# A change to a kernel

A Trainium2 kernel in raw Bass. Each change is traced through the code before it is run; then its result is given, and at the end why.

## The inputs

From the reference program:

~~~python
kernel_name = 'mk_gnn_preln_d4_gnn_r8_44f73b'
~~~

The reference program's inputs, by name, type and shape:

~~~text
x: float32 [5000, 128]
src: int32 [80000]
dst: int32 [80000]
edge_attr_32: float32 [80000, 32]
edge_type_8: int32 [80000]
edge_weight: float32 [80000]
L0_gnn_W: float32 [128, 128]
L0_gnn_W_edge: float32 [32, 128]
L0_gnn_att_src: float32 [128]
L0_gnn_att_dst: float32 [128]
L0_gnn_att_edge: float32 [128]
L0_gnn_bias: float32 [128]
L1_gnn_weight: float32 [128, 128]
L1_gnn_bias: float32 [128]
L2_gnn_W_l1: float32 [256, 128]
L2_gnn_b_l1: float32 [256]
L2_gnn_W_r1: float32 [256, 128]
L2_gnn_W_l2: float32 [256, 256]
L2_gnn_b_l2: float32 [256]
L2_gnn_W_r2: float32 [256, 256]
L2_gnn_W_l3: float32 [128, 256]
L2_gnn_b_l3: float32 [128]
L2_gnn_W_r3: float32 [128, 256]
L2_gnn_W_proj: float32 [128, 256]
L3_gnn_W1: float32 [8, 128, 256]
L3_gnn_root1: float32 [128, 256]
L3_gnn_b1: float32 [256]
L3_gnn_W2: float32 [8, 256, 256]
L3_gnn_root2: float32 [256, 256]
L3_gnn_b2: float32 [256]
L3_gnn_W3: float32 [8, 256, 128]
L3_gnn_root3: float32 [256, 128]
L3_gnn_b3: float32 [128]
~~~

## The kernel

This version passes the check below. Parts that the changes do not touch are left out, as marked.

~~~python
from contextlib import ExitStack
import concourse.bass as bass
from concourse import mybir
from concourse.alu_op_type import AluOpType as ALU
F32, I32, BF16, F16 = mybir.dt.float32, mybir.dt.int32, mybir.dt.bfloat16, mybir.dt.float16
ACT = mybir.ActivationFunctionType
AX = mybir.AxisListType.X
P = 128
N, D, HID = 5000, 128, 256
EDGES, EDIM, RELS = 80000, 32, 8
T = EDGES // P
RQ, RB = 125, 5
BLOCKS = -(-N // P)
NP = BLOCKS * P
# ... lines 15 to 18 left out
TP = 640
LO = 40
ROW = 640
# ... lines 22 to 25 left out
BATCH = 16
# ... lines 27 to 30 left out
QUAD = 4
QWIN = 64
# ... lines 33 to 56 left out
def build(nc, a, out):
    ctx = ExitStack()
    with ctx:
# ... lines 60 to 62 left out
        def sem(name):
            if name not in made:
                made[name] = ctx.enter_context(nc.semaphore(name))
            return made[name]
        X = sb("X", [P, NP])
        ACC_A = sb("ACC_A", [P, 2, NP])
        ACC_B = sb("ACC_B", [P, 2, NP])
        MULTI = sb("MULTI", [P, NP])
        SCR = sb("SCR", [P, 6144])
# ... lines 72 to 75 left out
        WGT = sb("WGT", [P, TP])
# ... lines 77 to 83 left out
        QSEL = sb("QSEL", [P, 4, QUAD, QWIN])
        unit_at = sb("unit_at", [1, 2 * UNITS], I32)
        many = sb("many", [1, 1], I32)
        ones_h = sb("ones_h", [P, P], BF16)
        ident_h = sb("ident_h", [P, P], BF16)
        zeros = sb("zeros", [P, D])
        ident = sb("ident", [P, P])
        ones = sb("ones", [P, P])
# ... lines 92 to 108 left out
        small = sb("small", [P, 3 * BATCH])
# ... lines 110 to 121 left out
        before = sb("before", [P, P])
        watt = sb("watt", [P, 2])
        PS = ctx.enter_context(nc.psum_tensor("PS", [P, 8, 512], F32))
# ... lines 125 to 145 left out
        part_in = SCR[:, 4096:4608].rearrange("p (u c n) -> p u c n", u=2, c=2)
# ... lines 147 to 153 left out
        flatA = ACC_A[:, :, :].rearrange("p c n -> p (c n)")
        flatB = ACC_B[:, :, :].rearrange("p c n -> p (c n)")
# ... lines 156 to 167 left out
        def long_row(at, n=ROW):
            return flatA[0:RQ, at:at + n]
# ... lines 170 to 175 stand in the diff
        row_lo, row_rest, row_below = (flatB[0:RQ, 8192 + k * ROW:8192 + (k + 1) * ROW] for k in range(3))
        logit_part = SCR[:, 4800:4800 + 3 * LO // 2].bitcast(BF16)[0:HI, :].rearrange("p (k l) -> p k l", k=3)
# ... lines 178 to 180 left out
        node_rows = flatA[0:2, 0:NP]
# ... lines 182 to 184 left out
        src_col = SCR[:, 2560:3200]
# ... lines 186 to 189 left out
        digit, digit_low = (MULTI[:, k * TP:k * TP + T] for k in (2, 3))
        rel_row = MULTI[0:RQ, 4 * TP:5 * TP].rearrange("q (b j) -> q b j", b=RB)
# ... lines 192 to 198 stand in the diff
        OFFS = flatB[:, 1280:1280 + SPANS]
        iota_pairs = flatB[:, 1600:1920].bitcast(F16)
# ... lines 201 to 208 left out
        unit_sum = flatB[0:1, 9984:9985]
        unit_whole = FIRST_TILE[:, 0:SPANS]
# ... lines 211 to 217 stand in the diff
        X_h = X[:, :].bitcast(BF16)
        ring_h = ring_flat[:, 0:2560].bitcast(BF16)
        wide = [v.bitcast(BF16).rearrange("p (b f) -> p b f", f=HID) for v in (flatB[:, 0:NP], flatB[:, NP:2 * NP], ACC_A[:, 1, :])]
# ... lines 221 to 233 left out
        PAIR_IN = ACC_A[:, 0, :].bitcast(F16).rearrange("p (u s c) -> p u s c", u=2, s=PER_BLOCK)
# ... lines 235 to 240 left out
        run_back, chosen_back, node = EWT[0:RQ, 0:ROW], REL[0:RQ, 0:ROW], WGT[0:RQ, 0:ROW]
# ... lines 242 to 251 left out
        adst_d = dram("adst_d", (NP,))
        adst_windows = dram("adst_windows", (NP - NEAR + 1, NEAR))
        tab = [dram("tab_l0", (NP, D)), dram("tab_l1", (NP, D)), dram("tab_l2a", (NP, D)),
               dram("tab_l2b", (NP, HID)), dram("tab_l2c", (NP, D)), dram("tab_l3a", (NP * RELS, HID)),
               dram("tab_l3b", (NP * RELS, HID)), dram("tab_l3c", (NP * RELS, D))]
        x_d = [dram(f"x_{n}", (NP, D)) for n in ("in", "l0", "l1", "l2", "l2r")]
        part_d = [dram(f"part_{n}", (NP + P, D)) for n in range(HALF)]
# ... lines 259 to 271 stand in the diff
            for u in range(2):
                body(0, u)
            with eng.Fori(1, GROUPS // 2) as i:
# ... lines 275 to 299 left out
        def block_cols(v, b):
            return v[:, bass.ds(b * P, P)]
# ... lines 302 to 329 left out
        def rounds(eng):
            eng.wait_ge(sem("handed"), HANDED["spans_known"])
            return eng.value_load(spans[0:1, 0:1], min_val=1, max_val=NP // WIN + 2)
        def near_rounds(eng):
            eng.wait_ge(sem("handed"), HANDED["spans_known"])
            return eng.value_load(spans[0:1, 3:4], min_val=1, max_val=NP // NEAR + 2)
        def unit_total(eng):
            eng.wait_ge(sem("handed"), HANDED["units_known"])
# ... lines 338 to 340 left out
        def windows(eng, regs, first, width=WIN):
            eng.load(regs, first)
            return [eng.snap(r, min_val=0, max_val=NP - width) for r in regs]
# ... lines 344 to 352 stand in the diff
        TABLES = {5: (1, 4), 6: (2, 4), 7: (2, 2)}
        HOTS_OF = {0: 0, 5: 1, 6: 2, 7: 3}
# ... lines 355 to 369 left out
        def _(sp):
# ... lines 371 to 410 left out
            sp.wait_ge(sem("handed"), HANDED["base_made"])
# ... lines 412 to 417 left out
            sp.wait_ge(sem("handed"), HANDED["hi_made"])
# ... lines 419 to 470 left out
            sp.wait_ge(sem("handed"), HANDED["wgt_made"])
# ... lines 472 to 488 left out
            sp.wait_ge(sem("handed"), HANDED["src_col"])
# ... lines 490 to 521 left out
            def parts(g):
                if g >= 2:
                    sp.wait_ge(sem("parts_added"), (g - 1) * HALF)
                for n in range(HALF):
                    sp.dma_start(parts_in[:, g % 2, n, :].rearrange("p (b f) -> p b f", f=D),
                                 part_d[n][0:NP, :].rearrange("(p b) f -> p b f", p=P)[:, g * 4:(g + 1) * 4, :]).then_inc(sem(f"parts_in{g % 2}"), 16)
# ... lines 528 to 602 left out
            def store_first(b):
                sp.wait_ge(sem("first_out"), 4 * (b + 1))
                sp.dma_start(tab[5].rearrange("(n h) f -> n (h f)", n=NP)[b * P:(b + 1) * P, :], unit_rows[:, b % 2, :]).then_inc(sem(f"table_out{b % 2}"), 16)
# ... lines 606 to 649 left out
        def _(pool):
            pool.memset(X[:, (BLOCKS - 1) * P:NP], 0.0).then_inc(sem("x_padded"), 1)
# ... lines 652 to 655 left out
            pool.memset(ident[:, :], 0.0).then_inc(sem("ident0"), 1)
            spare_rows = spare[:, :]
            for v, pat, mul in ((iotaW[:, :], [[1, WIN]], 0), (iotaL[:, :], [[1, QWIN]], 0),
                                (iotaR[:, :], [[1, RELS]], 0), (part[:, :], [[0, 1]], 1), (spare_rows, [[0, 1]], 1), (minus_part[:, :], [[0, 1]], -1)):
                pool.iota(v, pat, base=NP if v is spare_rows else 0, channel_multiplier=mul, allow_small_or_imprecise_dtypes=True).then_inc(sem("const"), 1)
            pool.memset(ones[:, :], 1.0).then_inc(sem("const"), 1)
# ... lines 662 to 668 left out
            pool.wait_ge(sem("handed"), HANDED["vrow_made"])
            for c in range(RB):
                v = ea[c % 2].rearrange("p (j f) -> p j f", f=EDIM)
                pool.wait_ge(sem(f"ea_loaded{c % 2}"), 16 * (c // 2 + 1))
                pool.tensor_tensor(v, v, vrow[0:RQ, :].unsqueeze(1).to_broadcast([RQ, P, EDIM]), ALU.mult).then_inc(sem("ea_weighted"), 1)
# ... lines 674 to 687 left out
            def gather(p):
# ... lines 689 to 695 left out
                if p == 5:
                    pool.wait_ge(sem("handed"), HANDED["key_made"])
# ... lines 698 to 752 left out
        def _(act):
# ... lines 754 to 756 left out
            act.wait_ge(sem("handed"), HANDED["watt_made"])
            nc.scalar.copy(vB[:, :], small[0:EDIM, 0:1].to_broadcast([EDIM, P])).then_inc(sem("vB_made"), 1)
# ... lines 759 to 771 left out
            def span_out(n, at, v, stored):
                act.wait_ge(sem("span_mm"), n + 3)
                act.wait_ge(sem(f"span_stored{v}"), stored * 16 + 16)
                nc.scalar.copy(SPAN_OUT[:, v, :].rearrange("p (h c) -> p h c", h=2), PS[:, 6:8, 0:SPAN_COLS // 2]).then_inc(sem("span_out"), 1)
# ... lines 776 to 801 left out
            def block_turned(n, u):
                act.wait_ge(sem("h_turned"), n + 1)
                nc.scalar.copy(part_hid[:, u, 0, :], PS[:, 5, 2 * P:3 * P]).then_inc(sem("ht_made"), 1)
# ... lines 805 to 810 left out
            def unit_rows_out(p, m, k, b, u, r):
# ... lines 812 to 815 left out
                nc.scalar.copy(unit_rows[:, u, m * 512:(m + 1) * 512], PS[:, 6 + m % 2, :]).then_inc(sem("unit_outd" if m % 2 else "unit_outa"), 1)
            def l0(i, u):
                g = 2 * i + u
                act.wait_ge(sem("ln0_mm"), g + 1)
                nc.scalar.copy(node_rows[:, bass.ds(g * GN, GN)], PS[0:2, u, :]).then_inc(sem("asrow_done"), 1)
# ... lines 821 to 831 left out
            def hot(i, s):
                act.wait_ge(sem("hot_abs"), 3 * i + s // 2 + 1)
                nc.scalar.activation(hot_hi[:, s, :], hot_hi[:, s, :], ACT.Relu, bias=ones[0:HI, 0:1], scale=-1.0).then_inc(sem("hot_made"), 1)
            def hots(i):
                distance(i, 0)
                distance(i, 2)
                hot(i, 0)
                distance(i, 4)
                hot(i, 2)
                hot(i, 4)
            act.wait_ge(sem("const"), 10)
            act.wait_ge(sem("handed"), HANDED["quads_rel"])
# ... lines 844 to 847 left out
            act.wait_ge(sem("handed"), HANDED["exp_in"])
            nc.scalar.activation(alpha, alpha, ACT.Exp).then_inc(sem("exp_out"), 1)
            act.wait_ge(sem("zero_made"), 1)
# ... lines 851 to 857 stand in the diff
                    norm_block(nth_block(act, km, k, b, 0), u)
                if j == 11:
                    block_turned(nth_block(act, km, k, b, 0), u)
                if j == 13:
                    act.wait_ge(sem("rows_mm"), nth_block(act, km, k, b, 0) + 1)
                    act.wait_ge(sem(f"tab_out{u}"), nth_pair(act, km, k, r, 0) + 16)
                    nc.scalar.copy(part_out[:, u, 0:D], PS[:, 5, 0:D]).then_inc(sem("rows_out"), 1)
            dense_steps(0, l1_dense)
            with act.Fori(0, km) as k:
                def spread_copy(q):
                    act.wait_ge(sem("b_mm"), k * HALVES + q + 1)
                    nc.scalar.copy(spread_flat, windows_out[0:WIN, :]).then_inc(sem("b_ready"), 1)
                def rows_copy(q, h):
                    act.wait_ge(sem("msg_mm"), k * HALVES + q + 2)
                    nc.scalar.copy(ring[:, h * HALF:(h + 1) * HALF, 0:D], rows_out.rearrange("p (s f) -> p s f", f=D)).then_inc(sem("msg_out"), 1)
# ... lines 873 to 903 left out
            with act.Fori(0, nu) as j:
                act.wait_ge(sem("span_mm"), km * SPANS + j + 3)
                act.wait_ge(sem("unit_stored"), j * 16 + 16)
                nc.scalar.copy(SPAN_OUT[:, 0, :].rearrange("p (h c) -> p h c", h=2), PS[:, 6:8, 0:SPAN_COLS // 2]).then_inc(sem("span_out"), 1)
# ... lines 908 to 911 left out
            for g in range(GROUPS):
# ... lines 913 to 922 left out
                nc.scalar.copy(group_part(0, g), stage[:, u, 0, :]).then_inc(sem("rows_h"), 1)
            def sum_units(conv):
                width = CONVS[conv][0]
                with act.Fori(0, nu) as j:
                    act.wait_ge(sem("unit_mm"), nu * conv + j + 2)
                    act.wait_ge(sem("unit_taken"), nu * conv + j + 1)
                    nc.scalar.copy(unit_out[:, 0:width, :], PS[:, 2, 0:width * SPAN].rearrange("p (c d) -> p c d", c=width)).then_inc(sem("unit_sum"), 1)
# ... lines 930 to 942 left out
            def first_part(conv, b):
                act.wait_ge(sem("rows"), conv * BLOCKS + b + 1)
                dst, width = (wide[0][:, b, :], HID) if conv == 0 else (rows_part(0, b), D)
                nc.scalar.copy(dst, PS[:, 6 + b % 2, 0:width]).then_inc(sem("first_part"), 1)
# ... lines 947 to 952 left out
            for b in range(BLOCKS + 2):
                if b < BLOCKS:
# ... lines 955 to 958 left out
                    nc.scalar.copy(own[:, b % 2, :, :], PS[:, b % 2, HID:2 * HID].rearrange("p (c n) -> p c n", c=2)).then_inc(sem("own"), 1)
# ... lines 960 to 972 left out
            def first_turned(b):
# ... lines 974 to 977 left out
                nc.scalar.copy(part_hid[:, u, 0, :], PS[:, 4, 0:P]).then_inc(sem("first_part"), 1)
            def first_units(b):
# ... lines 980 to 984 left out
                for m in range(4):
# ... lines 986 to 988 left out
                    nc.scalar.copy(unit_rows[:, u, m * 512:(m + 1) * 512], PS[:, 6 + m % 2, :]).then_inc(sem("first_out"), 1)
# ... lines 990 to 998 left out
            def hidden(p, acc, k, b, u, added):
                act.wait_ge(sem("psum_free"), added)
                nc.scalar.activation(part_hid[:, u, :, :], block_cols2(acc, b), ACT.Relu).then_inc(sem("hid_made"), 1)
# ... lines 1002 to 1017 left out
            def e8_dense(j, k, b, u, r, added):
                if j == 0:
                    act.wait_ge(sem("psum_free"), added)
                    act.wait_ge(sem("e8_tr"), nth_block(act, km, k, b, 0) + 1)
                    nc.scalar.copy(part_in[:, u, 0, :], block_cols(ACC_B[:, 0, :], b)).then_inc(sem("hid_made"), 1)
            dense_steps(7, e8_dense)
        @block.vector
        def _(dve):
# ... lines 1026 to 1049 left out
            vec.memset(REL[:, :], -1.0).then_inc(sem("cleared"), 1)
            vec.memset(TYP[:, :], 0.0).then_inc(sem("cleared"), 1)
            vec.memset(SRC[:, T:TP], 0).then_inc(sem("cleared"), 1)
# ... lines 1053 to 1059 stand in the diff
            vec.tensor_copy(dst_f, dst_r).then_inc(sem("dst_f"), 1)
            vec.tensor_copy(src_f, src_r).then_inc(sem("rows_made"), 1)
            vec.tensor_copy(typ_f, typ_r).then_inc(sem("rows_made"), 1)
# ... lines 1063 to 1069 left out
            digits(src_row, long_row(8 * ROW).bitcast(I32), row_lo, row_rest, row_below)
            vec.tensor_tensor(hi_b.rearrange("q b j -> q (b j)"), row_lo, row_below, ALU.subtract).then_inc(sem("handed"), 1)
            dve.wait_ge(sem("dst_f"), 1)
            vec.tensor_reduce(high_f, dst_f, AX, ALU.max).then_inc(sem("dst_f"), 1)
            vec.tensor_reduce(base_f, dst_f, AX, ALU.min).then_inc(sem("handed"), 1)
            dve.wait_ge(sem("handed"), HANDED["base_made"])
# ... lines 1076 to 1082 stand in the diff
                vec.tensor_copy(by_row(v)[:, 4, :], PS[:, 2 * n + 1, 0:RQ]).then_inc(sem("cols_done"), 1)
            link(vec.tensor_copy(rel_row, rel_f))
            link(vec.tensor_copy(tiles_from[0:RQ, :], base_f))
            link(vec.tensor_copy(dst_back, dst_row[:, ::-1]))
            link(vec.tensor_tensor(new_dst[:, 1:ROW], dst_row[:, 1:ROW], dst_row[:, 0:ROW - 1], ALU.not_equal))
            link(vec.tensor_scalar(new_dst[:, 1:ROW], new_dst[:, 1:ROW], NEG, None, ALU.mult))
            link(vec.tensor_tensor(new_dst_back[:, 1:ROW], dst_back[:, 1:ROW], dst_back[:, 0:ROW - 1], ALU.not_equal))
            link(vec.tensor_scalar(new_dst_back[:, 1:ROW], new_dst_back[:, 1:ROW], NEG, None, ALU.mult))
            link(vec.tensor_copy(carry[:, 0:1], dst_row[:, 0:1]))
            link(vec.tensor_copy(carry[:, 1:2], dst_row[:, ROW - 1:ROW]))
# ... lines 1093 to 1103 left out
            dve.sem_inc(sem("handed"), 1)
            dve.wait_ge(sem("turned"), TURNED["vrow_mm"])
            link(vec.tensor_copy(vrow[:, :], PS[:, 6, 0:EDIM]))
            dve.sem_inc(sem("handed"), 1)
            dve.wait_ge(sem("turned"), TURNED["wT_tr"])
# ... lines 1109 to 1126 left out
            def spans_step(g):
# ... lines 1128 to 1151 left out
                    dve.sem_inc(sem("handed"), 1)
                if g == 6:
                    vec.tensor_tensor(QDIFF.rearrange("o (g e) -> o g e", e=QUAD), BASEF.rearrange("o (g e) -> o g e", e=QUAD),
                                      QBASEF[:, :].unsqueeze(2).to_broadcast([1, TP // QUAD, QUAD]), ALU.subtract).then_inc(sem("handed"), 1)
                    dve.wait_ge(sem("turned"), TURNED["ends_tr"])
                    link(vec.tensor_copy(first_dst, PS[0:1, 7, 0:RQ]))
                    link(vec.tensor_copy(last_dst, PS[0:1, 7, P:P + RQ]))
                    dve.sem_inc(sem("handed"), 1)
# ... lines 1160 to 1186 left out
            def round_start(tag, k):
# ... lines 1188 to 1203 left out
                vec.tensor_scalar(to, bases, koff[0:1, :], float(NP - width), ALU.add, ALU.min).then_inc(s, 1)
# ... lines 1205 to 1222 left out
            dve.wait_ge(sem("turned"), TURNED["shift_mm"])
            vec.tensor_tensor(QREL[:, 0:500], REL[:, 0:500], PS[:, 2, 0:500], ALU.add)
            link(vec.tensor_tensor(QREL[:, 500:TP], REL[:, 500:TP], PS[:, 3, 0:TP - 500], ALU.add))
            dve.sem_inc(sem("handed"), 1)
# ... lines 1227 to 1233 left out
            dve.sem_inc(sem("handed"), 1)
            def low_digits(q, s):
                if not isinstance(q, int) or q >= 5:
                    dve.wait_ge(sem("picked"), q - 4)
                vec.tensor_tensor(picks[:, s], iotaL[:, 0:LO].unsqueeze(1).to_broadcast([P, 5, LO]),
                                  cols(SLO, q, 5).unsqueeze(2).to_broadcast([P, 5, LO]), ALU.is_equal).then_inc(sem("pick_hot"), 1)
# ... lines 1240 to 1246 left out
            def hot(i, s):
# ... lines 1248 to 1252 left out
                vec.tensor_scalar(hot_hi[:, s, :], hi_bc[:, s, :], part[0:HI, :], None, ALU.is_equal).then_inc(sem("hot_dve"), 1)
# ... lines 1254 to 1271 left out
            dve.sem_inc(sem("handed"), 1)
            dve.wait_ge(sem("aed_made"), RB)
            dve.wait_ge(sem("turned"), TURNED["asrc_tr"])
            link(vec.memset(adst_row, 0.0))
            ka = near_rounds(dve)
            with dve.Fori(0, ka) as k:
# ... lines 1278 to 1280 left out
                def near(w):
                    vec.scalar_tensor_tensor(in_place[w % 2], rel_row, float(w), ad_win[:, :, w:w + 1].to_broadcast([RQ, RB, P]),
                                             ALU.is_equal, ALU.mult).then_inc(sem("near_step"), 1)
# ... lines 1284 to 1300 left out
                vec.tensor_scalar(tile_at, tiles_from[0:RQ, :], float(NP - NEAR), None, ALU.min).then_inc(sem("ad_at"), 1)
# ... lines 1302 to 1306 left out
            link(vec.tensor_copy(alpha_back, alpha[:, ::-1]))
            link(vec.tensor_tensor_scan(peak, new_dst, alpha, NEG, ALU.add, ALU.max))
            link(vec.tensor_tensor_scan(peak_back, new_dst_back, alpha_back, NEG, ALU.add, ALU.max))
            dve.sem_inc(sem("handed"), 1)
            dve.wait_ge(sem("turned"), TURNED["peaks_tr"])
            link(vec.tensor_tensor(left[:, 1:RQ], PS[0:1, 7, 0:RQ - 1], cut_in[:, 1:RQ], ALU.add))
            link(vec.tensor_tensor(right[:, 0:RQ - 1], PS[0:1, 7, P + 1:P + RQ], cut_in[:, 1:RQ], ALU.add))
            link(vec.memset(right[:, RQ - 1:RQ], NEG))
            link(vec.tensor_copy(right_in, right[:, ::-1]))
            link(vec.tensor_tensor_scan(carried, gate, left, NEG, ALU.add, ALU.max))
            link(vec.tensor_tensor_scan(carried_back, gate_back, right_in, NEG, ALU.add, ALU.max))
            link(vec.tensor_copy(right, carried_back[:, ::-1]))
            dve.sem_inc(sem("handed"), 1)
            dve.wait_ge(sem("turned"), TURNED["carries_tr"])
            link(vec.tensor_copy(carry, PS[0:RQ, 7, 2 * P:2 * P + 2]))
            link(vec.tensor_tensor_scan(peak, new_dst, alpha, carry[:, 0:1], ALU.add, ALU.max))
            link(vec.tensor_tensor_scan(peak_back, new_dst_back, alpha_back, carry[:, 1:2], ALU.add, ALU.max))
# ... lines 1324 to 1329 stand in the diff
            dve.sem_inc(sem("handed"), 1)
            every = ones[:, 0:1]
            dve.wait_ge(sem("span_iota"), 3)
            link(vec.tensor_copy(ones_h[:, :], ones[:, :]))
            link(vec.tensor_copy(ident_h[:, :], ident[:, :]))
            link(vec.memset(KEY[:, T:TP], -1.0e6))
            link(vec.memset(LOW[:, T:TP], 0.0))
            vec.tensor_copy(src_col[:, 0:T], SRC[:, 0:T]).then_inc(sem("handed"), 1)
# ... lines 1338 to 1341 left out
            dve.wait_ge(sem("turned"), TURNED["base_bc"])
# ... lines 1343 to 1352 left out
            dve.sem_inc(sem("handed"), 1)
            dve.wait_ge(sem("turned"), TURNED["spans_tr"])
# ... lines 1355 to 1360 left out
            def span_hots(at, tile, v):
                for e in range(QUAD):
                    vec.tensor_scalar(LOWS[:, v, e, :], iota_low, LOW[:, bass.ds(tile + e, 1)], None, ALU.is_equal)
                for e in range(QUAD):
                    ins = vec.tensor_scalar(PAIRS[:, v, e, :], iota_pairs, KEY[:, bass.ds(tile + e, 1)], OFFS[:, bass.ds(at, 1)], ALU.subtract, ALU.is_equal)
# ... lines 1366 to 1370 left out
            def sums(p, dense):
                c = PASS[p]
                acc, C = c["acc"], chunks(p)
                rounds_reset(f"p{p}")
                with dve.Fori(0, km) as k:
                    kq = dve.snap((km * ORD[p] + k) * QUADS)
                    round_start(f"p{p}", k)
# ... lines 1378 to 1384 stand in the diff
                            .then_inc(sem("s_ready"), 1)
                    def quad(g, s, first):
# ... lines 1387 to 1395 stand in the diff
                        added = dve.snap(kq + TURN // QUAD * i + (CREDIT + 1))
                        if p == 0:
                            dve.load(regs[0:8], TURN_AT[0:1, bass.ds(8 * i, 8)])
                            bases = [dve.snap(x, min_val=0, max_val=NP - QWIN) for x in regs[0:4]]
                            tiles = [dve.snap(x, min_val=0, max_val=T - 1) for x in regs[4:8]]
                        else:
                            bases = windows(dve, regs[0:4], QBASE[0:1, bass.ds(4 * i, 4)], QWIN)
# ... lines 1403 to 1419 left out
            def sums_by_source():
# ... lines 1421 to 1424 left out
                with dve.Fori(0, km) as k:
                    round_start("p1", k)
                    dve.wait_ge(sem("handed"), HANDED["src_col"])
# ... lines 1428 to 1437 left out
                    def half(q, h, uses, landed, late, extra=None):
# ... lines 1439 to 1444 left out
                        for j in range(HALF):
                            vec.scalar_tensor_tensor(twins[:, j, :], src_bc[:, h, j * P:(j + 1) * P], src_col[:, bass.ds(q * HALF + j, 1)],
                                                     before[:, :], ALU.is_equal, ALU.mult).then_inc(c, 1)
                        if landed is not None or q:
                            dve.wait_ge(sem("b_mm"), k * HALVES + q)
                        vec.tensor_tensor(SEL[:, :, :], iotaK[:, :].unsqueeze(1).to_broadcast([P, HALF, WIN]),
                                          cols(REL, q, HALF).unsqueeze(2).to_broadcast([P, HALF, WIN]), ALU.is_equal).then_inc(c, 1)
# ... lines 1452 to 1500 left out
            def block_scale(n):
                dve.wait_ge(sem("std_made"), n + 1)
                vec.reciprocal(rstd[:, 0:1], std[:, 0:1]).then_inc(sem("norm_step"), 1)
                dve.wait_ge(sem("norm_step"), n * 5 + 4)
                vec.scalar_tensor_tensor(shift[:, 0:1], group_mv[:, 0, 0:1], -1.0, rstd[:, 0:1], ALU.mult, ALU.mult).then_inc(sem("norm_step"), 1)
            def l1_dense(j, k, b, u, r, added):
# ... lines 1507 to 1522 stand in the diff
                dve.wait_ge(sem(f"parts_in{g % 2}"), (g // 2 + 1) * (16 * HALF))
                for n in range(HALF):
# ... lines 1525 to 1529 left out
            link(vec.tensor_tensor(unit_count, BEFORE[:, 1:SPANS + 1], FIRST_F[:, 0:SPANS], ALU.subtract))
# ... lines 1531 to 1534 left out
            link(vec.tensor_tensor_scan(unit_upto, ones[0:1, 0:1].to_broadcast([1, SPANS]), unit_count, 0.0, ALU.mult, ALU.add))
            link(vec.tensor_tensor(unit_from, unit_upto, unit_count, ALU.subtract))
# ... lines 1537 to 1539 left out
            dve.sem_inc(sem("handed"), 1)
            dve.wait_ge(sem("turned"), TURNED["units_bc"])
# ... lines 1542 to 1550 left out
            dve.sem_inc(sem("handed"), 1)
            dve.wait_ge(sem("turned"), TURNED["units_tr"])
            link(vec.tensor_copy(unit_at[:, :], PS[0:1, 6, 0:2 * UNITS]))
            dve.sem_inc(sem("handed"), 1)
# ... lines 1555 to 1570 left out
            for g in range(GROUPS):
# ... lines 1572 to 1576 left out
                vec.tensor_tensor(group_part(2, g), rest, group_part(1, g), ALU.subtract).then_inc(sem("rows_split"), 1)
# ... lines 1578 to 1596 left out
            def other_parts(conv, b):
# ... lines 1598 to 1603 left out
                vec.tensor_tensor(part_at[2], rest, part_at[1], ALU.subtract).then_inc(sem("split"), 1)
# ... lines 1605 to 1610 left out
            def summed(b):
# ... lines 1612 to 1616 left out
                vec.tensor_tensor(part_hid[:, u, :, :], PS[:, 4 + u, 0:HID].rearrange("p (c n) -> p c n", c=2), own[:, u, :, :], ALU.add).then_inc(sem("summed"), 1)
# ... lines 1618 to 1624 left out
            def edge_counts(b):
# ... lines 1626 to 1653 left out
                    dve.sem_inc(sem("handed"), 1)
                if b == 21:
                    dve.wait_ge(sem("turned"), TURNED["run_ends_tr"])
# ... lines 1657 to 1677 left out
                    dve.sem_inc(sem("handed"), 1)
                if b == 25:
                    dve.wait_ge(sem("turned"), TURNED["run_carries_tr"])
# ... lines 1681 to 1692 left out
                    dve.sem_inc(sem("handed"), 1)
                if b == 37:
                    dve.wait_ge(sem("turned"), TURNED["counts_tr"])
# ... lines 1696 to 1699 left out
                    vec.scalar_tensor_tensor(SRC[:, 0:T], SRC[:, 0:T], float(RELS), TYP[:, 0:T], ALU.mult, ALU.add).then_inc(sem("handed"), 1)
# ... lines 1701 to 1709 left out
            def fourth_x(b):
# ... lines 1711 to 1725 left out
                vec.reciprocal(rstd[:, 0:1], std[:, 0:1]).then_inc(sem("norm3"), 1)
# ... lines 1727 to 1748 left out
        def _(pe):
            mm = nc.tensor.matmul
# ... lines 1751 to 1763 left out
            nc.tensor.transpose(PS[0:1, 7, P:P + RQ], carry[:, 1:2], ident[0:RQ, 0:RQ]).then_inc(sem("turned"), 1)
            pe.wait_ge(sem("vB_made"), 1)
            mm(PS[:, 6, 0:EDIM], vB[:, :], ident[0:EDIM, 0:EDIM], start=True, stop=True).then_inc(sem("turned"), 1)
# ... lines 1767 to 1769 left out
            ins.then_inc(sem("turned"), 1)
# ... lines 1771 to 1781 left out
            pe.wait_ge(sem("handed"), HANDED["vrow_made"])
            def l0(i, u):
# ... lines 1784 to 1787 left out
                mm(PS[0:2, u, :], watt[:, 0:2], stage2[:, u, 0, :], start=True, stop=True).then_inc(sem("ln0_mm"), 1)
            ahead_loop(pe, lambda i, u: transpose_group(0, i, u), l0)
            pe.wait_ge(sem("handed"), HANDED["quads_diff"])
            mm(PS[:, 2, 0:500], ones[0:1, :], QDIFF[:, 0:500], start=True, stop=True)
            mm(PS[:, 3, 0:TP - 500], ones[0:1, :], QDIFF[:, 500:TP], start=True, stop=True).then_inc(sem("turned"), 1)
            pe.wait_ge(sem("handed"), HANDED["quads_rel"])
            pe.wait_ge(sem("handed"), HANDED["logits_split"])
            pe.wait_ge(sem("asrow_done"), GROUPS)
            pe.wait_ge(sem("handed"), HANDED["ends_kept"])
            def rows_of_logits(i, s):
# ... lines 1798 to 1804 left out
                for j in range(5):
                    for n in range(3):
                        ins = mm(PS[:, s, j * LO:(j + 1) * LO], hot_hi[:, s, j * P:(j + 1) * P], logit_part[:, n, :], start=n == 0, stop=n == 2)
# ... lines 1808 to 1813 left out
            pe.wait_ge(sem("handed"), HANDED["asrc_made"])
            for b in range(RB):
                ins = nc.tensor.transpose(PS[0:RQ, 5 + b // 4, (b % 4) * P:(b % 4 + 1) * P], by_row(ASRC)[:, b, :], ident[:, :])
            ins.then_inc(sem("turned"), 1)
            pe.wait_ge(sem("handed"), HANDED["row_peaks"])
            nc.tensor.transpose(PS[0:1, 7, 0:RQ], peak[:, ROW - 1:ROW], ident[0:RQ, 0:RQ])
            nc.tensor.transpose(PS[0:1, 7, P:P + RQ], peak_back[:, ROW - 1:ROW], ident[0:RQ, 0:RQ]).then_inc(sem("turned"), 1)
# ... lines 1821 to 1827 stand in the diff
            mm(PS[:, 6, 0:500], ones[0:1, :], BASEF[:, 0:500], start=True, stop=True)
            mm(PS[:, 7, 0:T - 500], ones[0:1, :], BASEF[:, 500:T], start=True, stop=True).then_inc(sem("turned"), 1)
            pe.wait_ge(sem("handed"), HANDED["spans_counted"])
            for c in range(3):
                ins = nc.tensor.transpose(PS[0:1, 7, P * (c + 1):P * (c + 2)], count_a[:, c:c + 1], ident[:, :])
            ins.then_inc(sem("turned"), 1)
            km = rounds(pe)
            def span_sums(v):
                for e in range(QUAD):
                    for h in range(2):
                        ins = mm(PS[:, 6 + h, 0:SPAN_COLS // 2], LOWS[:, v, e, :], PAIRS[:, v, e, h * (SPAN_COLS // 2):(h + 1) * (SPAN_COLS // 2)],
# ... lines 1839 to 1844 left out
            def sums(p, dense):
                c = PASS[p]
                C = c["F"] // P
                with pe.Fori(0, km) as k:
# ... lines 1849 to 1852 left out
                    def tile(g, s, e, slot, landed, end):
                        if e % 2 == 0:
                            pe.wait_ge(sem(f"pair_in{slot // 2}"), landed)
                        if e == 0:
                            pe.wait_ge(sem("s_ready"), kr * (QUADS + AHEAD) + g + 1)
                            pe.wait_ge(sem("psum_free"), kq + g + 1)
# ... lines 1859 to 1867 stand in the diff
                        added = pe.snap(kq + TURN // QUAD * i + CREDIT)
                        for j in range(TURN):
                            tile(4 * i + j // QUAD, j // QUAD, j % QUAD, j, kr * (32 * TURNS + 16 * (j < 2)) + i * 32 + 32, QUAD - 1)
# ... lines 1871 to 1879 left out
            def root(w, src, halves, kc, n, u):
                pe.wait_ge(sem("rooted"), n + 1)
                for o in range(halves):
                    for ch in range(kc):
                        lhs = w[:, o * P:(o + 1) * P] if kc == 1 else w[:, ch, o * P:(o + 1) * P]
                        ins = mm(PS[:, 5, HID + o * P:HID + (o + 1) * P], lhs, src[:, u, ch, :], start=ch == 0, stop=ch == kc - 1)
                ins.then_inc(sem("root"), 1)
            def unit(p, m, k, b, u):
# ... lines 1888 to 1890 left out
                for ch in range(kc):
                    at = (ch * units + m) * 512
                    ins = mm(PS[:, 6 + m % 2, :], part_hid[:, u, ch, :], relw[:, at:at + 512], start=ch == 0, stop=ch == kc - 1)
                ins.then_inc(sem("unit"), 1)
# ... lines 1895 to 1901 stand in the diff
                    pe.wait_ge(sem("h_made"), n + 1)
                    nc.tensor.transpose(PS[:, 5, 2 * P:3 * P], part_out[:, u, D:2 * D], ident[:, :]).then_inc(sem("h_turned"), 1)
                if j == 12:
                    pe.wait_ge(sem("ht_made"), n + 1)
                    pe.wait_ge(sem("rows_out"), n + 1)
                    mm(PS[:, 5, 0:P], part_hid[:, u, 0, :], W1[:, :], start=True, stop=True).then_inc(sem("rows_mm"), 1)
            sums(0, l1_dense)
            with pe.Fori(0, km) as k:
                def windows_by_source(q):
                    pe.wait_ge(sem("same_made"), k * HALVES + q + 1)
                    for j in range(HALF):
                        ins = mm(windows_out[0:WIN, j * P:(j + 1) * P], SEL[:, j, :], same[:, j, :], start=True, stop=True)
# ... lines 1914 to 1938 left out
            pe.wait_ge(sem("handed"), HANDED["units_row"])
# ... lines 1940 to 1942 left out
            mm(PS[:, 7, 0:SPANS], ones[0:1, :], unit_from, start=True, stop=True).then_inc(sem("turned"), 1)
            pe.wait_ge(sem("handed"), HANDED["units_col"])
# ... lines 1945 to 1949 left out
            ins.then_inc(sem("turned"), 1)
# ... lines 1951 to 2035 left out
            def second_rows(b):
# ... lines 2037 to 2044 left out
                mm(PS[:, 6 + u, D:2 * D], ones[0:1, :], brow[0:1, 1, :], start=False, stop=True).then_inc(sem("rows"), 1)
            def edge_counts(b):
                if b == 20:
                    pe.wait_ge(sem("handed"), HANDED["ends_made"])
                    for k in range(4):
                        ins = nc.tensor.transpose(PS[0:RELS, 2, k * P:k * P + RQ], ends[:, k * RELS:(k + 1) * RELS], ident[0:RQ, 0:RQ])
                    ins.then_inc(sem("turned"), 1)
                if b == 24:
                    pe.wait_ge(sem("handed"), HANDED["run_carries"])
                    for k, v in enumerate((into, into_back)):
                        ins = nc.tensor.transpose(PS[0:RQ, 2, k * RELS:(k + 1) * RELS], v[:, 0:RQ], ident[0:RELS, 0:RELS])
                    ins.then_inc(sem("turned"), 1)
                if b == 36:
                    pe.wait_ge(sem("handed"), HANDED["counts_made"])
                    for k in range(RB):
                        ins = nc.tensor.transpose(PS[:, 2 + k // 4, (k % 4) * RQ:(k % 4 + 1) * RQ], edge_count[:, k * P:(k + 1) * P], ident[0:RQ, 0:RQ])
                    ins.then_inc(sem("turned"), 1)
# ... lines 2062 to 2073 left out
            def third_turned(b):
# ... lines 2075 to 2078 left out
                nc.tensor.transpose(PS[:, 2 + u, 0:P], part_in[:, u, 0, :], ident[:, :]).then_inc(sem("pre"), 1)
            def third_hidden(b):
# ... lines 2081 to 2084 left out
                nc.tensor.transpose(PS[:, 4, 0:P], part_out[:, u, D:2 * D], ident[:, :]).then_inc(sem("rows"), 1)
            def third_units(b):
# ... lines 2087 to 2095 left out
                for m in range(4):
                    if 4 * b + m >= 2:
                        pe.wait_ge(sem("first_out"), 4 * b + m - 1)
                    mm(PS[:, 6 + m % 2, :], part_hid[:, u, 0, :], relw_first[:, m * 512:(m + 1) * 512], start=True, stop=True).then_inc(sem("first_unit"), 1)
# ... lines 2100 to 2131 left out
            def e8_dense(j, k, b, u, r, added):
                if j == 2:
                    pe.wait_ge(sem("hid_made"), nth_block(pe, km, k, b, 2) + 1)
                    pe.wait_ge(sem("e8_out"), nth_block(pe, km, k, b, 0) + 1)
                    nc.tensor.transpose(PS[:, 4 + u, 0:D], part_in[:, u, 0, :], ident[:, :]).then_inc(sem("e8_tr"), 1)
# ... lines 2137 to 2150 left out
~~~

## The check

Each version is built for the chip and then run in the instruction-level simulator with its race detector on. The run must end, and the outputs must be finite and agree with the reference within bounds. A version can fail by a data race, a semaphore race, a deadlock, NaN or inf, wrong values, a read of memory that it has not written, or a refusal by the build. The simulator fills memory that was never written with NaN and refuses most reads of bytes that still belong to an earlier tile.

## Change 1, to the kernel above

~~~diff
--- before.py
+++ after.py
@@ -170,6 +170,7 @@
         src_row, dst_row = (long_row(k * ROW) for k in (4, 5))
         new_dst, new_dst_back, alpha, alpha_back, peak = (long_row(6912 + k * ROW) for k in range(5))
         adst_row = row_array(8)
+        same_dst, same_dst_back = new_dst, new_dst_back
         ea = [flatB[0:RQ, 4096 * u:4096 * (u + 1)] for u in range(2)]
         peak_back, dst_back, peak_turned = (flatB[0:RQ, 8192 + k * ROW:8192 + (k + 1) * ROW] for k in range(3))
         carry = flatB[0:RQ, 10112:10114]
@@ -192,7 +193,8 @@
         in_place = [MULTI[0:RQ, k * TP:(k + 1) * TP].rearrange("q (b j) -> q b j", b=RB) for k in (2, 3)]
         def edge_row(k):
             return MULTI[0:1, 5 * TP + 64 + P * k:5 * TP + 64 + P * k + RQ]
-        first_dst, last_dst, cut_in, cut_row, gate, gate_back, left, right, right_in, carried, carried_back = (edge_row(k) for k in range(11))
+        first_dst, last_dst, cut_in, cut_row, gate, gate_back, left, right, right_in, carried, carried_back, joined, pass_on, pass_back = \
+            (edge_row(k) for k in range(14))
         relw = X[:, 0:4096]
         relw_first = ACC_A[:, 1, 0:4096]
         KEY, LOW = (flatB[:, k * TP:(k + 1) * TP] for k in range(2))
@@ -211,7 +213,6 @@
         unit_upto = BEFORE[:, 0:SPANS]
         QHOT = SCR[:, 0:512].bitcast(BF16).rearrange("p (s e w) -> p s e w", s=4, e=QUAD)
         row_low, row_high = (SCR[:, 640 + k * TP:640 + k * TP + T].bitcast(I32) for k in range(2))
-        tiny = small[:, 40:41]
         span_from, count_a, count_b = (small[:, 16 + 3 * k:19 + 3 * k] for k in range(3))
         unit_no, unit_span, unit_off, unit_tile = (small[:, 25 + 2 * k:27 + 2 * k] for k in range(4))
         junk_row = SCR[:, 1920:2420]
@@ -259,13 +260,13 @@
         pairs_d = dram("pairs_d", (SPANS, P, SPAN_COLS), F16)
         units_d = dram("units_d", (UNITS, P, SPAN_COLS), F16)
         more_d = [dram(f"more_{c}", (P, width * NP)) for width, c in CONVS]
-        PASS = {0: dict(F=D, wt=WGT, acc=ACC_A, ones=True),
-                5: dict(F=HID, wt=WGT, acc=ACC_B, ones=False),
-                6: dict(F=HID, wt=WGT, acc=ACC_A, ones=False),
-                7: dict(F=D, wt=WGT, acc=ACC_B, ones=False)}
+        PASS = {0: dict(F=D, wt=WGT, acc=ACC_A, degrees=True),
+                5: dict(F=HID, wt=WGT, acc=ACC_B, degrees=False),
+                6: dict(F=HID, wt=WGT, acc=ACC_A, degrees=False),
+                7: dict(F=D, wt=WGT, acc=ACC_B, degrees=False)}
         SPAN_STEPS = (3, 7, 11, 15)
         def chunks(p):
-            return 2 if PASS[p]["F"] == HID or PASS[p]["ones"] else 1
+            return PASS[p]["F"] // P
         def rows_of(v):
             return v.rearrange("(q b j) -> q b j", q=RQ, j=P)
         def group_loop(eng, body):
@@ -344,9 +345,9 @@
         def five(q):
             return BASEK[0:1, bass.ds(q * 8, HALF)]
         HANDED = {name: 1 + n for n, name in enumerate(("hi_made", "base_made", "watt_made", "vrow_made", "spans_known", "quads_diff", "ends_kept", "quads_rel",
-                                                        "logits_split", "asrc_made", "row_peaks", "row_carries", "exp_in", "wgt_made", "src_col",
+                                                        "logits_split", "asrc_made", "row_peaks", "row_carries", "exp_in", "row_sums", "sum_carries", "weighted", "wgt_made", "src_col",
                                                         "spans_counted", "units_row", "units_col", "units_known", "ends_made", "run_carries", "counts_made", "key_made"))}
-        TURNED = {name: 1 + n for n, name in enumerate(("ends_tr", "vrow_mm", "wT_tr", "shift_mm", "asrc_tr", "peaks_tr", "carries_tr", "weights_tr", "base_bc",
+        TURNED = {name: 1 + n for n, name in enumerate(("ends_tr", "vrow_mm", "wT_tr", "shift_mm", "asrc_tr", "peaks_tr", "carries_tr", "sums_tr", "sum_carries_tr", "weights_tr", "base_bc",
                                                         "spans_tr", "units_bc", "units_tr", "run_ends_tr", "run_carries_tr", "counts_tr"))}
         CHUNKS = 16 * (T // 25)
         block = ctx.enter_context(nc.Block())
@@ -851,7 +852,6 @@
             act.wait_ge(sem("turned"), TURNED["weights_tr"])
             nc.scalar.copy(MULTI[:, :], zeros[:, 0:1].to_broadcast([P, NP])).then_inc(sem("exp_out"), 1)
             nc.scalar.copy(ACC_A[:, 0, :], zeros[:, 0:1].to_broadcast([P, NP])).then_inc(sem("exp_out"), 1)
-            nc.scalar.copy(ACC_A[:, 1, :], tiny.to_broadcast([P, NP])).then_inc(sem("exp_out"), 1)
             km = rounds(act)
             def l1_dense(j, k, b, u, r, added):
                 if j == 8:
@@ -1053,7 +1053,6 @@
             vec.memset(EWT[:, :], 0.0).then_inc(sem("cleared"), 1)
             vec.memset(WGT[:, T:TP], 0.0).then_inc(sem("cleared"), 1)
             vec.memset(SLO[:, T:TP], 0.0).then_inc(sem("cleared"), 1)
-            vec.memset(tiny, 1e-16).then_inc(sem("cleared"), 1)
             vec.memset(new_dst[:, 0:1], 0.0).then_inc(sem("cleared"), 1)
             vec.memset(new_dst_back[:, 0:1], 0.0).then_inc(sem("cleared"), 1)
             dve.wait_ge(sem("rows_loaded"), 64)
@@ -1076,7 +1075,7 @@
             dve.wait_ge(sem("dst_f"), 2)
             vec.tensor_tensor(rel_f, dst_f, base_f.unsqueeze(2).to_broadcast([RQ, RB, P]), ALU.subtract).then_inc(sem("rows_made"), 1)
             dve.sem_inc(sem("rows_made"), 1)
-            dve.wait_ge(sem("cleared"), 9)
+            dve.wait_ge(sem("cleared"), 8)
             for n, v in enumerate((SRC, TYP, REL, EWT)):
                 dve.wait_ge(sem("rows_tr"), n + 1)
                 vec.tensor_copy(by_row(v)[:, 0:4, :], PS[:, 2 * n, 0:4 * RQ].rearrange("p (b q) -> p b q", b=4)).then_inc(sem("cols_done"), 1)
@@ -1324,6 +1323,35 @@
             link(vec.tensor_copy(peak_turned, peak_back[:, ::-1]))
             link(vec.tensor_tensor(peak, peak, peak_turned, ALU.max))
             vec.tensor_tensor(alpha, alpha, peak, ALU.subtract).then_inc(sem("handed"), 1)
+            link(vec.tensor_scalar(same_dst, new_dst, 0.0, None, ALU.is_equal))
+            link(vec.tensor_scalar(same_dst_back, new_dst_back, 0.0, None, ALU.is_equal))
+            link(vec.tensor_scalar(joined[:, 1:RQ], cut_in[:, 1:RQ], 0.0, None, ALU.is_equal))
+            link(vec.tensor_scalar(pass_on, gate, 0.0, None, ALU.is_equal))
+            link(vec.tensor_scalar(pass_back, gate_back, 0.0, None, ALU.is_equal))
+            dve.wait_ge(sem("exp_out"), 1)
+            link(vec.tensor_copy(alpha_back, alpha[:, ::-1]))
+            link(vec.tensor_tensor_scan(peak, same_dst, alpha, 0.0, ALU.mult, ALU.add))
+            link(vec.tensor_tensor_scan(peak_back, same_dst_back, alpha_back, 0.0, ALU.mult, ALU.add))
+            dve.sem_inc(sem("handed"), 1)
+            link(vec.memset(left[:, 0:1], 0.0))
+            link(vec.memset(right[:, RQ - 1:RQ], 0.0))
+            dve.wait_ge(sem("turned"), TURNED["sums_tr"])
+            link(vec.tensor_tensor(left[:, 1:RQ], PS[0:1, 7, 0:RQ - 1], joined[:, 1:RQ], ALU.mult))
+            link(vec.tensor_tensor(right[:, 0:RQ - 1], PS[0:1, 7, P + 1:P + RQ], joined[:, 1:RQ], ALU.mult))
+            link(vec.tensor_copy(right_in, right[:, ::-1]))
+            link(vec.tensor_tensor_scan(carried, pass_on, left, 0.0, ALU.mult, ALU.add))
+            link(vec.tensor_tensor_scan(carried_back, pass_back, right_in, 0.0, ALU.mult, ALU.add))
+            link(vec.tensor_copy(right, carried_back[:, ::-1]))
+            dve.sem_inc(sem("handed"), 1)
+            dve.wait_ge(sem("turned"), TURNED["sum_carries_tr"])
+            link(vec.tensor_copy(carry, PS[0:RQ, 7, 2 * P:2 * P + 2]))
+            link(vec.tensor_tensor_scan(peak, same_dst, alpha, carry[:, 0:1], ALU.mult, ALU.add))
+            link(vec.tensor_tensor_scan(peak_back, same_dst_back, alpha_back, carry[:, 1:2], ALU.mult, ALU.add))
+            link(vec.tensor_copy(peak_turned, peak_back[:, ::-1]))
+            link(vec.tensor_tensor(peak, peak, alpha, ALU.subtract))
+            link(vec.scalar_tensor_tensor(peak, peak, 1e-16, peak_turned, ALU.add, ALU.add))
+            link(vec.reciprocal(peak, peak))
+            vec.tensor_tensor(alpha, alpha, peak, ALU.mult).then_inc(sem("handed"), 1)
             dve.wait_ge(sem("turned"), TURNED["weights_tr"])
             link(vec.tensor_copy(by_row(WGT)[:, 0:4, :], PS[:, 0, 0:4 * RQ].rearrange("p (b q) -> p b q", b=4)))
             link(vec.tensor_copy(by_row(WGT)[:, 4, :], PS[:, 1, 0:RQ]))
@@ -1378,7 +1406,7 @@
                     def select(g, s):
                         there = iotaQ[:, :].unsqueeze(1).to_broadcast([P, QUAD, QWIN])
                         at = cols(QREL, g, QUAD).unsqueeze(2).to_broadcast([P, QUAD, QWIN])
-                        hot = QHOT if c["ones"] else QSEL
+                        hot = QHOT if c["degrees"] else QSEL
                         vec.tensor_tensor(hot[:, s, :, :], there, at, ALU.is_equal).then_inc(sem("s_hot"), 1)
                         dve.wait_ge(sem("s_hot"), HOTS_OF[p] * km * (QUADS + AHEAD) + k * (QUADS + AHEAD) + g + 1)
                         vec.tensor_tensor(QSEL[:, s, :, :], hot[:, s, :, :], cols(c["wt"], g, QUAD).unsqueeze(2).to_broadcast([P, QUAD, QWIN]), ALU.mult) \
@@ -1387,9 +1415,9 @@
                         select(g + AHEAD, (s + AHEAD) % 4)
                         dve.wait_ge(sem("mm_done"), kq + g + 2)
                         dve.wait_ge(sem("psum_free"), kq + g + CREDIT)
-                        if c["ones"]:
+                        if c["degrees"]:
                             v = MULTI[:, bass.ds(first, QWIN)]
-                            vec.tensor_tensor(v, v, PS[:, s, 2 * QWIN:3 * QWIN], ALU.add)
+                            vec.tensor_tensor(v, v, PS[:, s, QWIN:2 * QWIN], ALU.add)
                         v = acc[:, 0:C, bass.ds(first, QWIN)]
                         vec.tensor_tensor(v, v, PS[:, s, 0:C * QWIN].rearrange("p (c w) -> p c w", w=QWIN), ALU.add).then_inc(sem("psum_free"), 1)
                     def turn(i, b, u, r):
@@ -1507,16 +1535,13 @@
                 n = nth_block(dve, km, k, b, 0) if j in (1, 5) else None
                 if j == 1:
                     dve.wait_ge(sem("psum_free"), added)
-                    den = part_in[:, u, 1, :]
-                    vec.reciprocal(den, block_cols(ACC_A[:, 1, :], b)).then_inc(sem("mean_step"), 1)
-                    dve.wait_ge(sem("mean_step"), n * 3 + 1)
-                    vec.tensor_tensor(part_in[:, u, 0, :], block_cols(ACC_A[:, 0, :], b), den, ALU.mult).then_inc(sem("mean_step"), 2)
+                    vec.tensor_copy(part_in[:, u, 0, :], block_cols(ACC_A[:, 0, :], b)).then_inc(sem("summed_in"), 1)
                 if j == 5:
                     dve.wait_ge(sem("x_mm"), n + 1)
                     add_old_x(PS[:, 4, 0:P], k, b, u, r, n, 0)
                     block_stats(n, u)
                     block_scale(n)
-            dve.wait_ge(sem("exp_out"), 4)
+            dve.wait_ge(sem("exp_out"), 3)
             sums(0, l1_dense)
             sums_by_source()
             def add_parts(g):
@@ -1821,7 +1846,13 @@
             pe.wait_ge(sem("handed"), HANDED["row_carries"])
             nc.tensor.transpose(PS[0:RQ, 7, 2 * P:2 * P + 1], carried, ident[0:1, 0:1])
             nc.tensor.transpose(PS[0:RQ, 7, 2 * P + 1:2 * P + 2], right, ident[0:1, 0:1]).then_inc(sem("turned"), 1)
-            pe.wait_ge(sem("exp_out"), 1)
+            pe.wait_ge(sem("handed"), HANDED["row_sums"])
+            nc.tensor.transpose(PS[0:1, 7, 0:RQ], peak[:, ROW - 1:ROW], ident[0:RQ, 0:RQ])
+            nc.tensor.transpose(PS[0:1, 7, P:P + RQ], peak_back[:, ROW - 1:ROW], ident[0:RQ, 0:RQ]).then_inc(sem("turned"), 1)
+            pe.wait_ge(sem("handed"), HANDED["sum_carries"])
+            nc.tensor.transpose(PS[0:RQ, 7, 2 * P:2 * P + 1], carried, ident[0:1, 0:1])
+            nc.tensor.transpose(PS[0:RQ, 7, 2 * P + 1:2 * P + 2], right, ident[0:1, 0:1]).then_inc(sem("turned"), 1)
+            pe.wait_ge(sem("handed"), HANDED["weighted"])
             for b in range(RB):
                 ins = nc.tensor.transpose(PS[:, b // 4, (b % 4) * RQ:(b % 4 + 1) * RQ], alpha[:, b * P:(b + 1) * P], ident[0:RQ, 0:RQ])
             ins.then_inc(sem("turned"), 1)
@@ -1859,9 +1890,8 @@
                         hot = QSEL[:, s, e, :]
                         for ch in range(C):
                             ins = mm(PS[:, s, ch * QWIN:(ch + 1) * QWIN], ring[:, slot, ch * P:(ch + 1) * P], hot, start=e == 0 and ch == 0, stop=e == end, skip_group_check=True)
-                        if c["ones"]:
-                            mm(PS[:, s, QWIN:2 * QWIN], ones[:, :], hot, start=False, stop=e == end, skip_group_check=True)
-                            ins = mm(PS[:, s, 2 * QWIN:3 * QWIN], ones_h[:, :], QHOT[:, s, e, :], start=False, stop=e == end, skip_group_check=True)
+                        if c["degrees"]:
+                            ins = mm(PS[:, s, QWIN:2 * QWIN], ones_h[:, :], QHOT[:, s, e, :], start=False, stop=e == end, skip_group_check=True)
                         if e == end:
                             ins.then_inc(sem("mm_done"), 1)
                     def turn(i, b, u, r):
@@ -1895,7 +1925,7 @@
             def l1_dense(j, k, b, u, r, added):
                 n = nth_block(pe, km, k, b, 0) if j in (4, 11, 12) else None
                 if j == 4:
-                    pe.wait_ge(sem("mean_step"), n * 3 + 3)
+                    pe.wait_ge(sem("summed_in"), n + 1)
                     mm(PS[:, 4, 0:P], part_in[:, u, 0, :], W0[:, :], start=True, stop=False)
                     mm(PS[:, 4, 0:P], ones[0:1, :], brow[0:1, 0, :], start=False, stop=True).then_inc(sem("x_mm"), 1)
                 if j == 11:
~~~

### Trace

1. Hunks in order.
 - `same_dst, same_dst_back` become aliases of `new_dst, new_dst_back` (flatA, 6912 and 7552).
 - `edge_row` range grows from 11 to 14, adding `joined, pass_on, pass_back` in MULTI partition 0.
 - `tiny` (`small[:, 40:41]`) is dropped.
 - The PASS key `ones` becomes `degrees`; `chunks(0)` goes from 2 to 1.
 - HANDED gains `row_sums, sum_carries, weighted`; TURNED gains `sums_tr, sum_carries_tr`.
 - ACT loses the fill of `ACC_A[:, 1, :]` and one `exp_out` increment.
 - DVE loses the `tiny` memset; the `cleared` wait goes from 9 to 8.
 - DVE gains segment sums over `alpha` and a normalisation in place.
 - `select` uses the new key; the degree counts move in PS bank s from 2*QWIN:3*QWIN to QWIN:2*QWIN.
 - `l1_dense` copies instead of dividing; `mean_step` becomes `summed_in`; the `exp_out` wait goes from 4 to 3.
 - PE gains four transposes in bank 7, waits for `weighted` instead of `exp_out`, and drops the fp32 ones matmul.

2. Space of the edge rows. Row k starts at 5*640+64+128k. Row 13 starts at 3264+1664 = 4928 and ends at 5053; NP = 40*128 = 5120. It is in bounds. `rel_row` ends at 3200 and the digits lie at 1280 to 2560, so no printed view overlaps. ACT later fills all of MULTI with zeros, but only after `weights_tr`; PE produces that after `weighted`, hence after the last read of the edge rows.

3. Handed counts. The old list has `exp_in` at 13. The DVE order is now: `alpha - peak` then_inc (13), `sem_inc` after the first pair of scans (14), `sem_inc` after `right` is copied back (15), the final multiply's then_inc (16), and then `wgt_made` at 17. The list order agrees. `src_col` and later names shift by 3 together, and the printed waits go by name.

4. Turned counts. PE issues `peaks_tr` 6, `carries_tr` 7, `sums_tr` 8, `sum_carries_tr` 9, `weights_tr` 10 and then `base_bc` 11. Each new pair of transposes puts one increment on its last member; the Trainium skill's tensor-engine page says matmuls complete in program order, so one increment covers both.

5. Can the three engines wait in a circle? ACT waits for `exp_in` (13), runs Exp and gives `exp_out` 1. DVE gave 13 before it waits for `exp_out` 1. PE waits for 14, which DVE gives without needing PE. DVE then waits for turned 8, gives 15, waits for 9, gives 16; PE gives 10; ACT wakes on 10. No cycle. The two later `exp_out` increments follow turned 10, so the wait for 1 can only be met by Exp. The total is 1+2 = 3, which matches the new wait.

6. `cleared`: REL, TYP, SRC, EWT, WGT, SLO, `new_dst`, `new_dst_back` make 8. The removed ninth was `tiny`, whose only printed reader, the ACT fill, is also gone.

7. Order on DVE and aliasing. The subtraction into `alpha` is not linked; the five operations after it touch neither `alpha` nor `peak`. `alpha` is next read after `exp_out` 1, which follows Exp, which waited for 13. `new_dst` is rewritten in place after linked scans. The body of `link` is left out; its use on chained steps such as `alpha_back` then scan shows that it orders them. The memsets of `left[0]` and `right[124]` follow the wait for `carries_tr`, so PE's old read of `right` is over. `carried` and `right` are rewritten after that too. `peak` and `peak_back`, read by PE for `sums_tr`, are rewritten only after turned 9.

8. Bank 7. PE writes columns 0:125 and 128:253 after handed 14; DVE's last read of the bank, the copy into `carry`, was linked before 13. DVE reads for `left` and `right` after 8 and finishes before 15; PE writes columns 256 and 257 after 15; DVE reads them after 9. No two engines meet in the bank in printed lines. Each vector add or multiply takes one PSUM input only.

9. Are the sums right? `new_dst` holds 0 (or -0) and NEG, so `is_equal 0.0` gives 1 inside a run. Column 0 was memset to 0 and gives 1, so an incoming `carry` joins. The scan computes state = same*state + alpha, the operand order that the `unit_upto` scan also uses. For rows, `left[q] = tail[q-1]*joined[q]` and `carried[q] = pass_on[q]*carried[q-1] + left[q]`. If row q-1 is one single run and row q is joined to it, row q-1's tail is its whole sum and the previous carry must be added; otherwise it must not. The lines that form `gate` are left out, but the max version needs the same two conditions: a gate open too often would admit another node's peak. `left[0]` = 0 and the initial value 0 make row 0's carry 0. The backward direction is the mirror: `right[q]` takes the head of row q+1 through `joined[q+1]`, and `right[124]` = 0.

10. Can NEG leak into the sums? `left[0]` and `right[124]` were NEG-like for the maxima. Both are memset to 0 before the sum scans, and the two multiplies rewrite the rest. `carry` is reloaded from `carried` and `right`. No -large value remains.

11. The total is forward + backward - alpha, since both inclusive scans count the edge itself: `peak - alpha`, then `+1e-16`, then `+ peak_turned`. After the maximum is subtracted one exponent in each run is 1, so the sum is near 1 or more and the reciprocal is finite. 125 rows of 640 are exactly 80000 edges, so no padding enters. Dividing each weight before aggregation equals dividing the aggregate; the old denominator also held 1e-16. An isolated node gives 0 either way, since `ACC_A[:, 0, :]` is zeroed.

12. Memory during the longer life. `alpha` at flatA 8192:8832 and `alpha_back` at 8832:9472 lie in the half ACT no longer fills; `peak_back`, `peak_turned` and `carry` lie in flatB 8192 to 10114. Does anything overwrite them now? KEY, LOW, OFFS and `iota_pairs` are below 1920, `ea` ends at 8192, and `unit_sum` comes with the unit stage. No printed writer falls in the new interval.

13. Does anything still need `ACC_A[:, 1, :]` initialised? Pass 0 now adds to `acc[:, 0:1]`, and `l1_dense` reads only half 0. Pass 6 uses both halves, but pass 0 used to leave denominators there, so pass 6 could not have relied on this fill.

14. Pass 0 in PSUM. The message matmul with start at e == 0 clears bank s's bits and writes 0:64. The degree matmul with start False finds 64:128 clear, so it overwrites, then adds for e = 1..3, as the Trainium skill's PSUM page describes. DVE reads 64:128 into MULTI and 0:64 into ACC_A. `ones_h` and QHOT are both bf16. `ins` is the degree matmul, the last of the tile, so `mm_done` covers both.

15. `l1_dense`. DVE increments `summed_in` once per block, and PE waits for n+1: block 0 needs 1, block 39 needs 40, round 1 starts at 41. For reuse of `part_in[:, u, 0, :]` two blocks on, DVE at j == 5 waited for `x_mm` of the earlier block, so the old read is over. The wait on `psum_free` for `added` still orders the ACC_A adds before the copy. No printed wait on `mean_step` remains.

16. Later passes use `wt=WGT` too, but `node = WGT[0:RQ, 0:ROW]` shows that WGT is reused before them, so the normalised values need not survive. That refill is in left-out lines.

17. Weighing. Semaphore totals, banks, aliases and arithmetic all close. The riskiest new access is PE's transpose of `peak` and `carried` into bank 7 amid DVE's reads; `dve.wait_ge(sem("turned"), TURNED["sum_carries_tr"])` and the handed waits close it. The remaining risk is the unseen definition of `gate` and unseen users of MULTI above column 4672. The forecast is a pass.

Verdict before the run: it passes the check (chance of passing: 85 in 100).

### Result

The version passed the check. It also gave the right result on a Trainium2 chip.

## Why change 1 passed

A near version read memory that it had not written, or went out of bounds:

~~~text
RuntimeError: Attempt to read data for sbuf tensor MULTI (id: 9) accessed memory that's partially uninitialized
~~~

From that version to this one:

~~~diff
--- before.py
+++ after.py
@@ -1326,5 +1326,5 @@
             link(vec.tensor_scalar(same_dst, new_dst, 0.0, None, ALU.is_equal))
             link(vec.tensor_scalar(same_dst_back, new_dst_back, 0.0, None, ALU.is_equal))
-            link(vec.tensor_scalar(joined, cut_in, 0.0, None, ALU.is_equal))
+            link(vec.tensor_scalar(joined[:, 1:RQ], cut_in[:, 1:RQ], 0.0, None, ALU.is_equal))
             link(vec.tensor_scalar(pass_on, gate, 0.0, None, ALU.is_equal))
             link(vec.tensor_scalar(pass_back, gate_back, 0.0, None, ALU.is_equal))
~~~

The easiest place to break was the first element of `cut_in`. It is a 125-wide row of MULTI, on partition 0 from column 3264 + 2·128 = 3520. Both printed readers in the maximum stage use `cut_in[:, 1:RQ]`, because a cut lies between two rows and row 0 has none before it.

The near version ran `tensor_scalar(joined, cut_in, ...)` over all 125 elements. The simulator reported a MULTI read that is "partially uninitialized". The message names no column, but the one differing line adds exactly one read element, so the unwritten one is `cut_in[:, 0:1]`. The lines that write `cut_in` are left out. ACT's fill of MULTI waits for `weights_tr` and comes too late to help.

Here `joined[:, 1:RQ]` is made from `cut_in[:, 1:RQ]`. Both consumers, the multiplies into `left[:, 1:RQ]` and `right[:, 0:RQ - 1]`, read `joined[:, 1:RQ]`, so the unwritten first element of `joined` is never read. The two ends of the carries come from `memset(left[:, 0:1], 0.0)` and `memset(right[:, RQ - 1:RQ], 0.0)`. `gate` and `gate_back` were already read in full by the maximum scans, so `pass_on` and `pass_back` may read them whole. The rule, that a read such as this `tensor_scalar`'s must not touch unwritten memory, comes from the check and the message.

The trace in hindsight. The forecast was right, but the trace never asked whether `cut_in[:, 0:1]` is written. Step 9 used `joined` only from element 1, and step 2 checked the bounds of the new rows and not who initialises what they read. Steps 3 to 5 and 7 to 10 do close the other risks: handed 13 to 17, turned 8 to 10, bank 7 and the end values. Steps 9 and 17 rested on the left-out lines that form `gate`, step 7 on the body of `link`, and step 15 on `nth_block`. The simulator pass settles these for the inputs run, and the separate chip run gave the right result.

To carry over. When new code derives a row from one that earlier code reads only in part, as with `cut_in[:, 1:RQ]`, check that the new read stays inside the written elements and that every later read of the derived row does too.
